# A change to a kernel

A Trainium2 kernel in raw Bass. Each change is traced through the code before it is run; then its result is given, and at the end why.

## The inputs

From the reference program:

~~~python
kernel_name = 'mk_flamingo_gated_d1_seqx_r2_9a2bf4'
~~~

The reference program's inputs, by name, type and shape:

~~~text
x: float32 [2, 2048, 512]
ctx_512: float32 [2, 128, 256]
g_xattn: float32 [1]
g_ffn: float32 [1]
L0_xattn_Wq: float32 [512, 512]
L0_xattn_bq: float32 [512]
L0_xattn_Wk: float32 [256, 512]
L0_xattn_bk: float32 [512]
L0_xattn_Wv: float32 [256, 512]
L0_xattn_bv: float32 [512]
L0_xattn_Wo: float32 [512, 512]
L0_xattn_bo: float32 [512]
L0_ffn_ln_gamma: float32 [512]
L0_ffn_ln_beta: float32 [512]
L0_ffn_router_w: float32 [8, 512]
L0_ffn_w12: float32 [8, 4096, 512]
L0_ffn_w3: float32 [8, 512, 2048]
~~~

## The kernel

This version passes the check below. Parts that the changes do not touch are left out, as marked.

~~~python
import concourse.bass as bass
from concourse import mybir
from contextlib import ExitStack
def flamingo_gated_layer(
    nc: bass.Bass,
    x: bass.AP,
    ctx_img: bass.AP,
    g_xattn: bass.AP,
    g_ffn: bass.AP,
    Wq: bass.AP,
    bq: bass.AP,
    Wk: bass.AP,
# ... lines 13 to 23 left out
):
    fp32, f32r = mybir.dt.float32, mybir.dt.float32r
    i32, u32 = mybir.dt.int32, mybir.dt.uint32
# ... lines 27 to 29 left out
    P = 128
    B, S, D = x.shape
    LKV, DI = ctx_img.shape[1], ctx_img.shape[2]
    H = 16
    DK = D // H
    SCALE = float(DK) ** -0.5
    E, F2, _ = w12.shape
    F = F2 // 2
    TOPK = 2
    T = B * S
    CAP = -(-T * TOPK * 5 // (4 * E))
    EPS = 1e-5
    CLAMP = 10000.0
    KD = D // P
    KI = DI // P
    HG = H // KD
    TB = 2 * P
    NB = T // TB
    NBB = NB // B
    NT = CAP // P
    SB = 2 * P
    NSB = CAP // SB
    FC = 2 * P
    NCH = F // FC
    NU12 = 2 * FC // P
    NU3 = FC // P
# ... lines 56 to 62 stand in the diff
    with ExitStack() as whole:
        def sem(name):
            return whole.enter_context(nc.semaphore(name))
        stepped = {name: sem(f"stepped_{name}") for name in ("pool", "dve", "sp")}
        def wait_apart(eng, name, semaphore, value):
# ... lines 68 to 73 stand in the diff
                return stage.enter_context(nc.sbuf_tensor(name, shape, dt))
            upper = sb("upper", [P, P])
            ones = sb("ones", [P, P])
            zeros = sb("zeros", [P, 2 * ROW])
            expert_id = sb("expert_id", [P, E])
            neg_half = sb("neg_half", [P, 2])
            tok_count = sb("tok_count", [P, 2])
# ... lines 81 to 83 left out
            bv_row = sb("bv_row", [1, D])
            gamma_b = sb("gamma_b", [P, D])
# ... lines 86 to 88 left out
            wq_hi, wq_lo = (sb(f"wq_{h}", [P, KD, D], f32r) for h in ("hi", "lo"))
            wo_hi, wo_lo = (sb(f"wo_{h}", [P, KD, D], f32r) for h in ("hi", "lo"))
            k_hi, k_lo = ([sb(f"k_{h}{b}", [P, KD, HG * LKV], f32r) for b in range(B)] for h in ("hi", "lo"))
            v_hi, v_lo = ([sb(f"v_{h}{b}", [P, H, P], f32r) for b in range(B)] for h in ("hi", "lo"))
            xin = sb("xin", [P, 2, D])
            xT_hi, xT_lo = (sb(f"xT_{h}", [P, KD, TB], f32r) for h in ("hi", "lo"))
            qT_hi, qT_lo = (sb(f"qT_{h}", [P, KD, TB], f32r) for h in ("hi", "lo"))
            probs = [sb(f"probs{a}", [P, H, LKV]) for a in range(2)]
            pT_hi, pT_lo = (sb(f"pT_{h}", [P, H, TB], f32r) for h in ("hi", "lo"))
            aT_hi, aT_lo = (sb(f"aT_{h}", [P, KD, TB], f32r) for h in ("hi", "lo"))
# ... lines 99 to 117 left out
            chosen = sb("chosen", [P, 2, E])
            before = sb("before", [P, 2, E])
# ... lines 120 to 124 left out
            prep_loaded = sem("prep_loaded")
            consts_ready, prep_pe, prep_act, prep_dve, prep_pool = (
                sem(n) for n in ("consts_ready", "prep_pe", "prep_act", "prep_dve", "prep_pool"))
            zero_filled = sem("zero_filled")
            xin_loaded, xres_loaded, x1_stored = sem("xin_loaded"), sem("xres_loaded"), sem("x1_stored")
            w_ready, w_free = ([sem(f"{n}{i}") for i in range(2)] for n in ("w_ready", "w_free"))
            s_ready, s_free = sem("s_ready"), sem("s_free")
            pt_ready, pt_free = sem("pt_ready"), sem("pt_free")
            xhi_ready, qhi_ready, ahi_ready, pthi_ready = (
                sem(n) for n in ("xhi_ready", "qhi_ready", "ahi_ready", "pthi_ready"))
            max_ready, rs_ready, pn_ready = sem("max_ready"), sem("rs_ready"), sem("pn_ready")
            stats1_ready, rstd1_ready, xn_ready = sem("stats1_ready"), sem("rstd1_ready"), sem("xn_ready")
# ... lines 137 to 142 stand in the diff
            def unit(n, kind):
                if isinstance(n, int) and n == 0:
                    return {X: 2, Q: 3}[kind]
                at = 7 * n - 3 + kind
                if isinstance(n, int) and n >= NB - 1:
                    at = 7 * (NB - 1) - 3 + 5 * (n - NB + 1) + [V, O, N, L, C].index(kind)
                return at
            def steps(eng, step):
                step(0, 0, 0)
                step(1, 0, 0)
                with eng.Fori(2, NBB) as n:
# ... lines 154 to 161 left out
            with nc.Block() as block:
                @block.sync
                def _(sp):
                    def prep(dst, src, **kw):
                        sp.dma_start(dst, src, **kw).then_inc(prep_loaded, 16)
# ... lines 167 to 187 left out
                    sp.wait_ge(prep_pe, 2)
# ... lines 189 to 359 left out
                def _(dve):
# ... lines 361 to 365 left out
                    def settle():
                        wait_apart(dve, "dve", dve_done, state["base"] + state["k"])
# ... lines 368 to 463 left out
                    def step(n, b_s, b_v):
# ... lines 465 to 542 left out
                        if prior:
                            dve.wait_ge(chosen_ready, n)
                            for a in range(2):
                                dve.wait_ge(w_ready[a], unit(n, C) + 1)
                                nc.vector.tensor_tensor(prod[:, a, :, :], onehot[:, a, :, :],
                                                        bank[6 + a][:, 0:E].unsqueeze(1).to_broadcast([P, TOPK, E]),
                                                        ALU.mult).then_inc(w_free[a], 1)
# ... lines 550 to 567 left out
                            nc.vector.tensor_tensor(slot[:, :, :], slotf[:, :, :], over[:, :, :], ALU.add)\
                              .then_inc(slot_ready, 1)
                            done(nc.vector.tensor_scalar(tok_count[:, :], tok_count[:, :], float(-TB), None, ALU.add))
                        if has(n, 2):
                            stats1(n + 2)
                    def counted(n, b_s, b_v):
                        if isinstance(n, int) and n == 0:
                            step(n, b_s, b_v)
                            state["after0"] = state["base"] + state["k"]
                            return
                        late = max(0, n - (NB - 2)) if isinstance(n, int) else 0
                        state["base"], state["k"] = state["after0"] + PER_STEP * (n - 1) - STATS1 * late, 0
# ... lines 580 to 585 stand in the diff
                        n, at = 3 * len(pairs), 0
                        for (s_hi, s_lo), (m_hi, m_lo) in pairs:
                            for st, mv in ((s_hi, m_hi), (s_hi, m_lo), (s_lo, m_hi)):
                                last = nc.tensor.matmul(out_ap, st, mv, start=(at == 0), stop=(at == n - 1))
                                at += 1
                        return last
                    pe.wait_ge(prep_loaded, 16 * N_PREP)
                    pe.wait_ge(consts_ready, 2)
                    for b in range(B):
                        for k in range(KI):
                            nc.tensor.transpose(bank[b][:, k * P:(k + 1) * P], row[:, b, k * P:(k + 1) * P], ident[:, :])
                    for k in range(KD):
                        a, c = divmod(k, KD // 2)
                        last = nc.tensor.transpose(bank[2][:, k * E:(k + 1) * E],
                                                   row[0:E, a, DI + c * P:DI + (c + 1) * P], ident[0:E, 0:E])
                    last.then_inc(prep_pe, 1)
                    pe.wait_ge(prep_dve, 1)
                    ctxT = xnT
                    for b in range(B):
# ... lines 605 to 610 left out
                        last = nc.tensor.matmul(bank[6 + b][:, :], ones[0:1, :], bv_row[:, :], start=False, stop=True)
                    last.then_inc(prep_pe, 1)
                    pe.wait_ge(prep_dve, 3)
                    def transposes_x(blk, at):
                        pe.wait_ge(xn_ready, 2 * blk + 2)
                        for i in range(2):
                            if at is not None:
                                pe.wait_ge(w_free[i], at)
                            for kk in range(2):
                                for a in range(2):
                                    last = nc.tensor.transpose(bank[6 + i][:, kk * TB + a * P:kk * TB + (a + 1) * P],
                                                               xin[:, a, (2 * i + kk) * P:(2 * i + kk + 1) * P], ident[:, :])
                            last.then_inc(w_ready[i], 1)
                    def queries(blk, at):
                        pe.wait_ge(w_free[0], at)
                        pe.wait_ge(w_free[1], at)
                        for m in range(KD):
# ... lines 628 to 631 left out
                            if m % 2:
                                last.then_inc(w_ready[i], 1)
# ... lines 634 to 650 left out
                    def step(n, b_s, b_v):
# ... lines 652 to 657 left out
                        if prior:
                            pe.wait_ge(pt_free, 8 * n)
                            for i in range(2):
# ... lines 661 to 666 left out
                                last.then_inc(w_ready[i], 1)
# ... lines 668 to 684 left out
                        if prior:
                            for a in range(2):
                                pe.wait_ge(row_ready, 2 * (n - 1) + a + 1)
                                pe.wait_ge(w_free[a], unit(n, N))
                                for k in range(KD):
                                    last = nc.tensor.transpose(bank[6 + a][:, k * P:(k + 1) * P],
                                                               row[:, a, k * P:(k + 1) * P], ident[:, :])
                                last.then_inc(w_ready[a], 1)
                            for a in range(2):
                                pe.wait_ge(w_free[a], unit(n, L))
                                for k in range(KD):
                                    last = nc.tensor.matmul(bank[6 + a][:, 0:E], xnT[:, a, k, :], rwT[:, k, :],
                                                            start=(k == 0), stop=(k == KD - 1))
                                last.then_inc(w_ready[a], 1)
                        if has(n, 0):
                            probs_T(n, 1)
                        if prior:
                            pe.wait_ge(chosen_ready, n)
                            for a in range(2):
                                pe.wait_ge(w_free[a], unit(n, C))
                                nc.tensor.matmul(bank[6 + a][:, 0:E], upper[:, :], chosen[:, a, :], start=True, stop=False)
# ... lines 706 to 711 stand in the diff
            raw12 = [sb(f"raw12_{i}", [P, NU12, D]) for i in range(2)]
# ... lines 713 to 769 stand in the diff
                    def load_weights(e, c, par):
                        src12 = w12.rearrange("e (h c r p) d -> h e c p r d", h=2, c=NCH, p=P)
                        for half in range(2):
                            sp.dma_start(raw12[par][:, half * NU3:(half + 1) * NU3, :],
                                         src12[half, bass.ds(e, 1), c, :, :, :].rearrange("e p r d -> (e p) r d"))\
                              .then_inc(raw12_loaded[par], 16)
                        src3 = w3.rearrange("e (k p) (c f) -> e c p k f", p=P, f=FC)[bass.ds(e, 1), c, :, :, :]
                        sp.dma_start(raw3[par][:, :, :], src3.rearrange("e p k f -> (e p) k f"))\
                          .then_inc(raw3_loaded[par], 16)
                    load_weights(0, 0, 0)
# ... lines 780 to 923 stand in the diff
                        n, at = 3 * len(pairs), 0
                        for (s_hi, s_lo), (m_hi, m_lo) in pairs:
                            for st, mv in ((s_hi, m_hi), (s_hi, m_lo), (s_lo, m_hi)):
# ... lines 927 to 1012 stand in the diff
_OUTS = [((2, 2048, 512), 'float32')]
def kernel(**inputs):
    import numpy as _np
    import concourse.bacc as _bacc
    from concourse import mybir as _mybir
    from concourse.bass_utils import run_bass_kernel_spmd as _run
    nc = _bacc.Bacc("TRN2", target_bir_lowering=False, num_devices=1)
    arrays, args = {}, []
    for name in _INS:
        a = _np.ascontiguousarray(inputs[name])
        arrays[f"in_{name}_dram"] = a
        args.append(nc.dram_tensor(f"in_{name}_dram", a.shape, _mybir.dt.from_np(a.dtype), kind="ExternalInput").ap())
    for i, (shape, dtype) in enumerate(_OUTS):
        dt = _mybir.dt.from_np(_np.dtype(dtype))
        args.append(nc.dram_tensor(f"out_{i}_dram", shape, dt, kind="ExternalOutput").ap())
# ... lines 1028 to 1030 left out
~~~

## The check

Each version is built for the chip and then run in the instruction-level simulator with its race detector on. The run must end, and the outputs must be finite and agree with the reference within bounds. A version can fail by a data race, a semaphore race, a deadlock, NaN or inf, wrong values, a read of memory that it has not written, or a refusal by the build. The simulator fills memory that was never written with NaN and refuses most reads of bytes that still belong to an earlier tile.

## Change 1, to the kernel above

~~~diff
--- before.py
+++ after.py
@@ -56,7 +56,6 @@
     NU = NU12 + NU3
     ROW = D + 8
     C_TOK, C_W0, C_W1, C_IDX = D, D + 1, D + 2, D + 3
-    XR = 5
     x_tok = x.rearrange("b s d -> (b s) d")
     out_tok = out.rearrange("b s d -> (b s) d")
     xbuf = nc.dram_tensor("expert_rows", [E * CAP, ROW], fp32, kind="Internal").ap()
@@ -68,6 +67,7 @@
             eng.wait_ge(semaphore, value)
             eng.sem_inc(stepped[name], 1)
         ident = whole.enter_context(nc.sbuf_tensor("ident", [P, P], fp32))
+        counts = whole.enter_context(nc.sbuf_tensor("counts", [1, E], i32))
         bank = [whole.enter_context(nc.psum_tensor(f"bank{i}", [P, 512], fp32)) for i in range(8)]
         with ExitStack() as stage:
             def sb(name, shape, dt=fp32):
@@ -137,6 +137,7 @@
             stats2_ready, rstd2_ready, row_ready = sem("stats2_ready"), sem("rstd2_ready"), sem("row_ready")
             xb_ready, gap_ready, e1_ready = sem("xb_ready"), sem("gap_ready"), sem("e1_ready")
             chosen_ready, slot_ready, scattered = sem("chosen_ready"), sem("slot_ready"), sem("scattered")
+            sums_ready, counts_ready = sem("sums_ready"), sem("counts_ready")
             dve_done, pool_done = sem("dve_done"), sem("pool_done")
             N_PREP = 14
             V, X, O, Q, N, L, C = range(7)
@@ -580,6 +581,10 @@
                         step(n, b_s, b_v)
                         assert state["k"] == PER_STEP - (0 if has(n, 2) else STATS1), state["k"]
                     steps(dve, counted)
+                    settle()
+                    nc.vector.tensor_copy(chosen[:, 0, :], before[:, 0, :]).then_inc(sums_ready, 1)
+                    dve.wait_ge(counts_ready, 1)
+                    nc.vector.tensor_copy(counts[:, :], bank[0][0:1, 0:E])
                 @block.tensor
                 def _(pe):
                     def passes(out_ap, pairs):
@@ -706,6 +711,8 @@
                                 nc.tensor.matmul(bank[6 + a][:, 0:E], ones[:, :], before[:, a, :], start=False, stop=True)\
                                   .then_inc(w_ready[a], 1)
                     steps(pe, step)
+                    pe.wait_ge(sums_ready, 1)
+                    nc.tensor.matmul(bank[0][:, 0:E], ones[:, :], chosen[:, 0, :], start=True, stop=True).then_inc(counts_ready, 1)
         with ExitStack() as stage:
             def sb(name, shape, dt=fp32):
                 return stage.enter_context(nc.sbuf_tensor(name, shape, dt))
@@ -713,57 +720,82 @@
             raw3 = [sb(f"raw3_{i}", [P, KD, FC]) for i in range(2)]
             w12_hi, w12_lo = ([sb(f"w12_{h}{i}", [P, KD, NU12, P], f32r) for i in range(2)] for h in ("hi", "lo"))
             w3_hi, w3_lo = ([sb(f"w3_{h}{i}", [P, NU3, D], f32r) for i in range(2)] for h in ("hi", "lo"))
-            xrow = [sb(f"xrow{i}", [P, D]) for i in range(XR)]
+            xrow = sb("xrow", [P, NT, ROW])
             xT_hi, xT_lo = (sb(f"slotsT_{h}", [P, KD, CAP], f32r) for h in ("hi", "lo"))
             silu = [sb(f"silu{i}", [P, SB]) for i in range(2)]
             h32 = [sb(f"h32_{i}", [P, SB]) for i in range(2)]
-            h_hi, h_lo = ([sb(f"h_{h}{i}", [P, NU3, SB], f32r) for i in range(2)] for h in ("hi", "lo"))
+            h_hi, h_lo = ([sb(f"h_{h}{i}", [P, NU3, SB], f32r) for i in range(3)] for h in ("hi", "lo"))
             yacc = sb("yacc", [P, NT, D])
             yout = sb("yout", [P, NT, D])
-            meta = sb("meta", [P, NT, 4])
             first_is_e = sb("first_is_e", [P, NT])
             wdiff = sb("wdiff", [P, NT])
             wslot = sb("wslot", [P, NT])
             token = sb("token", [P, NT], i32)
             e_now = sb("e_now", [P, 1])
             raw12_loaded, raw3_loaded = ([sem(f"{n}_loaded{i}") for i in range(2)] for n in ("raw12", "raw3"))
-            xrow_loaded = [sem(f"xrow_loaded{i}") for i in range(XR)]
-            tp_ready = sem("tp_ready")
-            whi_ready, wlo_ready = sem("whi_ready"), sem("wlo_ready")
-            xThi_ready, xTlo_ready = sem("slotsT_hi_ready"), sem("slotsT_lo_ready")
+            xrow_loaded = sem("xrow_loaded")
+            tp_ready, hi_done, lo_done = sem("tp_ready"), sem("hi_done"), sem("lo_done")
             g_ready, u_ready = sem("g_ready"), sem("u_ready")
             silu_ready, h32_ready = sem("silu_ready"), sem("h32_ready")
             hhi_ready, hlo_ready = sem("hhi_ready"), sem("hlo_ready")
             y_ready, y_added = sem("y_ready"), sem("y_added")
             yout_ready, yout_free = sem("yout_ready"), sem("yout_free")
-            meta_loaded, weights_ready, added = sem("meta_loaded"), sem("weights_ready"), sem("added")
-            idx_done = sem("idx_done")
+            weights_ready, added, idx_done = sem("weights_ready"), sem("added"), sem("idx_done")
             GB, UB, YB, TBK = bank[0:2], bank[2:4], bank[4:6], bank[6:8]
             STEPS = NSB * NU3
+            BT = SB // P
             UNITS = NU * NCH + NT
-            ECH = E * NCH
-            def chunk_order(c):
-                order = []
-                for s in range(NSB):
-                    for j in range(NU3):
-                        order.append(("G1", s, j))
-                        if s == 0:
-                            order += [("U", 2 * j, 0), ("U", 2 * j + 1, 0)]
-                        if s == 1:
-                            order.append(("U", NU12 + j, 0))
-                    if c == NCH - 1:
-                        order += [("X", 2 * s, 0), ("X", 2 * s + 1, 0)]
-                    if s:
-                        order.append(("G2", s - 1, 0))
-                order.append(("G2", NSB - 1, 0))
-                return order
-            steps_before = lambda e, c: (e * NCH + c) * STEPS
-            tiles_before = lambda e, c: (e * NCH + c) * NT
-            def tp_at(e, c, u=None, t=None):
-                at = NU + NT + e * UNITS + c * NU
-                if t is None:
-                    return at + u + (2 if c == NCH - 1 and u >= NU12 else 0)
-                return at + t + (NU12 if t < 2 else NU)
+            hbuf = lambda s: 0 if s == 0 else 1 + s % 2
+            def blocks(eng, n_e, g1, g2, skip, end):
+                g1(0)
+                def level(s):
+                    def tail():
+                        if s < NSB:
+                            skip(s, NSB - s)
+                        g2(0, max(0, s - 2))
+                        if s > 1:
+                            g2(s - 1, s - 1)
+                        if s < NSB:
+                            end(s, NSB - s)
+                    if s == NSB:
+                        tail()
+                        return
+                    with eng.If(n_e > s * SB):
+                        g1(s)
+                        if s >= 2:
+                            g2(s - 1, s - 2)
+                        level(s + 1)
+                    with eng.Else():
+                        tail()
+                level(1)
+            def experts(eng, chunk):
+                with eng.Fori(0, E) as e:
+                    n_e = eng.value_load(counts[0:1, bass.ds(e, 1)], min_val=0, max_val=T)
+                    chunk(e, 0, 0, 0, n_e, True, False)
+                    with eng.Fori(0, NCH // 2 - 1) as pair:
+                        for i in (1, 2):
+                            chunk(e, pair * 2 + i, i % 2, pair + 1, n_e, False, False)
+                    chunk(e, NCH - 1, (NCH - 1) % 2, NCH // 2, n_e, False, True)
+            steps_before = lambda e, c: e * (NCH * STEPS) + c * STEPS
+            tiles_before = lambda e, c: e * (NCH * NT) + c * NT
+            units_ahead = NU + BT
+            def units_before(e, c, first):
+                return e * UNITS + units_ahead if first else e * UNITS + c * NU + (units_ahead + NT - BT)
+            def slots_at(t):
+                return NU12 + (t if t < BT else t - BT)
+            def w3_at(u, first, last):
+                return u + (NT - BT if first else BT if last else 0)
+            def units_of(s, j, first, last):
+                units = []
+                if s == 0:
+                    units += [("U", u, u) for u in (2 * j, 2 * j + 1)]
+                    if j == NU3 - 1 and (first or last):
+                        units += [("X", t, slots_at(t)) for t in (range(BT, 2 * BT) if first else range(BT))]
+                elif first and s < NSB - 1:
+                    t = BT * (s + 1) + j
+                    units.append(("X", t, slots_at(t)))
+                return units
+            ahead = [("U", u) for u in range(NU12)] + [("X", t) for t in range(BT)] + [("U", u) for u in range(NU12, NU)]
             with nc.Block() as block:
                 @block.sync
                 def _(sp):
@@ -780,144 +812,158 @@
                     load_weights(0, 1, 1)
                     with sp.Fori(0, E - 1) as e:
                         for c in range(NCH):
-                            sp.wait_ge(whi_ready, (e * NCH + c + 1) * NU)
+                            sp.wait_ge(lo_done, units_before(e, c, c == 0))
                             load_weights(e + (c + 2) // NCH, (c + 2) % NCH, c % 2)
                     for c in range(NCH - 1):
-                        sp.wait_ge(whi_ready, ((E - 1) * NCH + c + 1) * NU)
+                        sp.wait_ge(lo_done, units_before(E - 1, c, c == 0))
                         load_weights(E - 1 if c + 2 < NCH else 0, (c + 2) % NCH, c % 2)
                 @block.gpsimd
                 def _(pool):
-                    def load_slots(e, t):
-                        r = t % XR
-                        pool.dma_start(xrow[r][:, :], xbuf[bass.ds(e * CAP + t * P, P), 0:D]).then_inc(xrow_loaded[r], 16)
+                    def load_slots(e):
+                        pool.dma_start(xrow[:, :, :], xbuf[bass.ds(e * CAP, CAP), :].rearrange("(t p) c -> p t c", p=P))\
+                            .then_inc(xrow_loaded, 16)
                     nc.gpsimd.memset(e_now[:, :], 0.0).then_inc(idx_done, 1)
-                    pool.sem_inc(yout_free, NT)
-                    for t in range(NT):
-                        if t >= XR:
-                            wait_apart(pool, "pool", xTlo_ready, t - XR + 1)
-                        load_slots(0, t)
+                    pool.sem_inc(yout_free, 1)
+                    load_slots(0)
                     def expert(e, nxt):
-                        pool.dma_start(meta[:, :, :],
-                                       xbuf[bass.ds(e * CAP, CAP), D:D + 4].rearrange("(t p) c -> p t c", p=P))\
-                            .then_inc(meta_loaded, 16)
-                        wait_apart(pool, "pool", xTlo_ready, NT * (e + 1))
-                        for t in range(XR):
-                            load_slots(nxt, t)
-                        wait_apart(pool, "pool", meta_loaded, 16 * (e + 1))
+                        n_e = pool.value_load(counts[0:1, bass.ds(e, 1)], min_val=0, max_val=T)
+                        wait_apart(pool, "pool", xrow_loaded, 16 * (e + 1))
                         wait_apart(pool, "pool", idx_done, 3 * e + 1)
-                        nc.gpsimd.tensor_scalar(token[:, :], meta[:, :, 0], -1.0, float(T), ALU.mult, ALU.add)
-                        nc.gpsimd.tensor_scalar(first_is_e[:, :], meta[:, :, 3], e_now[:, 0:1], None, ALU.is_equal)
-                        nc.gpsimd.tensor_tensor(wdiff[:, :], meta[:, :, 1], meta[:, :, 2], ALU.subtract).then_inc(idx_done, 1)
+                        nc.gpsimd.tensor_scalar(token[:, :], xrow[:, :, C_TOK], -1.0, float(T), ALU.mult, ALU.add)
+                        nc.gpsimd.tensor_scalar(first_is_e[:, :], xrow[:, :, C_IDX], e_now[:, 0:1], None, ALU.is_equal)
+                        nc.gpsimd.tensor_tensor(wdiff[:, :], xrow[:, :, C_W0], xrow[:, :, C_W1], ALU.subtract)\
+                          .then_inc(idx_done, 1)
                         pool.wait_ge(idx_done, 3 * e + 2)
                         nc.gpsimd.tensor_tensor(wdiff[:, :], wdiff[:, :], first_is_e[:, :], ALU.mult).then_inc(idx_done, 1)
                         pool.wait_ge(idx_done, 3 * e + 3)
-                        nc.gpsimd.tensor_tensor(wslot[:, :], wdiff[:, :], meta[:, :, 2], ALU.add).then_inc(weights_ready, 1)
+                        nc.gpsimd.tensor_tensor(wslot[:, :], wdiff[:, :], xrow[:, :, C_W1], ALU.add).then_inc(weights_ready, 1)
                         nc.gpsimd.tensor_scalar_add(e_now[:, :], e_now[:, :], 1.0).then_inc(idx_done, 1)
-                        for t in range(NT):
-                            if t < XR:
-                                wait_apart(pool, "pool", xTlo_ready, NT * (e + 1) + t + 1)
-                                load_slots(nxt, t + XR)
+                        wait_apart(pool, "pool", lo_done, units_before(e, 0, True) + NU12 + NT - BT)
                         wait_apart(pool, "pool", idx_done, 3 * e + 4)
-                        for t in range(NT):
-                            wait_apart(pool, "pool", yout_ready, NT * (e + 1) + t + 1)
+                        load_slots(nxt)
+                        def add_rows(t, rows):
                             nc.gpsimd.indirect_dma_start(
                                 out=out_tok, out_offset=bass.IndirectOffsetOnAxis(ap=token[:, t:t + 1], axis=0),
-                                in_=yout[:, t, :], in_offset=None, bounds_check=T - 1, oob_is_err=False,
+                                in_=yout[:, rows, :], in_offset=None, bounds_check=T - 1, oob_is_err=False,
                                 compute_op=ALU.add).then_inc(added, 16)
+                        def scatter(s, place):
+                            for tt in range(BT):
+                                wait_apart(pool, "pool", yout_ready, NT * (e + 1) + BT * place + tt + 1)
+                                add_rows(BT * s + tt, BT * s + tt)
+                        def end(s, left):
+                            pool.sem_inc(yout_ready, BT * left)
+                            for t in range(BT * s, NT):
+                                add_rows(t, 0)
+                        blocks(pool, n_e, lambda s: None, scatter, lambda s, left: None, end)
                         wait_apart(pool, "pool", added, 16 * NT * (e + 1))
-                        pool.sem_inc(yout_free, NT)
+                        pool.sem_inc(yout_free, 1)
                     with pool.Fori(0, E - 1) as e:
                         expert(e, e + 1)
                     expert(E - 1, 0)
                 @block.scalar
                 def _(act):
-                    def w_hi(par, u, at):
+                    def hi_half(kind, i, par, at):
                         act.wait_ge(tp_ready, at + 1)
-                        if u < NU12:
-                            dst, src = w12_hi[par][:, :, u, :], TBK[u % 2][:, :].rearrange("p (k f) -> p k f", k=KD)
+                        src = TBK[i % 2][:, :]
+                        if kind == "X":
+                            dst, src = xT_hi[:, :, i * P:(i + 1) * P], src.rearrange("p (k t) -> p k t", k=KD)
+                        elif i < NU12:
+                            dst, src = w12_hi[par][:, :, i, :], src.rearrange("p (k f) -> p k f", k=KD)
                         else:
-                            dst, src = w3_hi[par][:, u - NU12, :], TBK[u % 2][:, :]
-                        nc.scalar.copy(dst, src).then_inc(whi_ready, 1)
-                    def slots_hi(t, at):
-                        act.wait_ge(tp_ready, at + 1)
-                        nc.scalar.copy(xT_hi[:, :, t * P:(t + 1) * P], TBK[t % 2][:, :].rearrange("p (k t) -> p k t", k=KD))\
-                          .then_inc(xThi_ready, 1)
+                            dst = w3_hi[par][:, i - NU12, :]
+                        nc.scalar.copy(dst, src).then_inc(hi_done, 1)
                     act.sem_inc(yout_ready, NT)
-                    for u in range(NU):
-                        w_hi(0, u, u)
-                    for t in range(NT):
-                        slots_hi(t, NU + t)
-                    with act.Fori(0, E) as e:
-                        for c in range(NCH):
-                            for what, i, j in chunk_order(c):
-                                q = i * NU3 + j
-                                if what == "G1":
-                                    at = steps_before(e, c) + q
-                                    act.wait_ge(g_ready, at + 1)
-                                    if c or q >= 2:
-                                        act.wait_ge(h32_ready, at - 1)
-                                    nc.scalar.activation(silu[q % 2][:, :], GB[q % 2][:, 0:SB], ACT.Silu).then_inc(silu_ready, 1)
-                                    act.wait_ge(h32_ready, at + 1)
-                                    nc.scalar.copy(h_hi[i % 2][:, j, :], h32[q % 2][:, :]).then_inc(hhi_ready, 1)
-                                elif what == "U":
-                                    w_hi((c + 1) % 2, i, tp_at(e, c, u=i))
-                                elif what == "X":
-                                    slots_hi(i, tp_at(e, c, t=i))
-                                elif c == NCH - 1:
-                                    if i == 0:
-                                        act.wait_ge(weights_ready, e + 1)
-                                        act.wait_ge(yout_free, NT * (e + 1))
-                                    for t in (2 * i, 2 * i + 1):
-                                        act.wait_ge(y_added, tiles_before(e, c) + t + 3)
-                                        nc.scalar.activation(yout[:, t, :], yacc[:, t, :], ACT.Copy,
-                                                             scale=wslot[:, t:t + 1]).then_inc(yout_ready, 1)
+                    for at, (kind, i) in enumerate(ahead):
+                        hi_half(kind, i, 0, at)
+                    def chunk(e, c, par, half, n_e, first, last):
+                        units = units_before(e, c, first)
+                        def g1(s):
+                            for j in range(NU3):
+                                q = s * NU3 + j
+                                at = steps_before(e, c) + q
+                                act.wait_ge(g_ready, at + 1)
+                                nc.scalar.activation(silu[q % 2][:, :], GB[q % 2][:, 0:SB], ACT.Silu).then_inc(silu_ready, 1)
+                                act.wait_ge(h32_ready, at + 1)
+                                nc.scalar.copy(h_hi[hbuf(s)][:, j, :], h32[q % 2][:, :]).then_inc(hhi_ready, 1)
+                                for kind, i, place in units_of(s, j, first, last):
+                                    hi_half(kind, i, 1 - par, units + place)
+                        def g2(s, place):
+                            if last:
+                                if place == 0:
+                                    act.wait_ge(weights_ready, e + 1)
+                                    act.wait_ge(yout_free, e + 1)
+                                for tt in range(BT):
+                                    t = BT * s + tt
+                                    act.wait_ge(y_added, tiles_before(e, c) + BT * place + tt + 3)
+                                    nc.scalar.activation(yout[:, t, :], yacc[:, t, :], ACT.Copy,
+                                                         scale=wslot[:, t:t + 1]).then_inc(yout_ready, 1)
+                        def skip(s, left):
+                            act.sem_inc(g_ready, NU3 * left)
+                            act.sem_inc(h32_ready, NU3 * left)
+                            if first and left > 1:
+                                act.sem_inc(tp_ready, BT * (left - 1))
+                        blocks(act, n_e, g1, g2, skip, lambda s, left: None)
+                        for u in range(NU12, NU):
+                            hi_half("U", u, 1 - par, units + w3_at(u, first, last))
+                    experts(act, chunk)
                 @block.vector
                 def _(dve):
-                    def w_lo(par, u, count):
-                        dve.wait_ge(whi_ready, count)
-                        if u < NU12:
-                            dst, src = w12_lo[par][:, :, u, :], TBK[u % 2][:, :].rearrange("p (k f) -> p k f", k=KD)
-                            hi = w12_hi[par][:, :, u, :]
+                    def lo_half(kind, i, par, at):
+                        dve.wait_ge(hi_done, at + 1)
+                        src = TBK[i % 2][:, :]
+                        if kind == "X":
+                            cols = slice(i * P, (i + 1) * P)
+                            dst, hi, src = xT_lo[:, :, cols], xT_hi[:, :, cols], src.rearrange("p (k t) -> p k t", k=KD)
+                        elif i < NU12:
+                            dst, hi, src = w12_lo[par][:, :, i, :], w12_hi[par][:, :, i, :], src.rearrange("p (k f) -> p k f", k=KD)
                         else:
-                            dst, src, hi = w3_lo[par][:, u - NU12, :], TBK[u % 2][:, :], w3_hi[par][:, u - NU12, :]
-                        nc.vector.tensor_tensor(dst, src, hi.bitcast(fp32), ALU.subtract).then_inc(wlo_ready, 1)
-                    def slots_lo(t, count):
-                        dve.wait_ge(xThi_ready, count)
-                        cols = slice(t * P, (t + 1) * P)
-                        nc.vector.tensor_tensor(xT_lo[:, :, cols], TBK[t % 2][:, :].rearrange("p (k t) -> p k t", k=KD),
-                                                xT_hi[:, :, cols].bitcast(fp32), ALU.subtract).then_inc(xTlo_ready, 1)
-                    dve.sem_inc(y_added, 2)
-                    for u in range(NU):
-                        w_lo(0, u, u + 1)
-                    for t in range(NT):
-                        slots_lo(t, t + 1)
-                    with dve.Fori(0, E) as e:
-                        for c in range(NCH):
-                            for what, i, j in chunk_order(c):
-                                q = i * NU3 + j
-                                if what == "G1":
-                                    at = steps_before(e, c) + q
-                                    dve.wait_ge(u_ready, at + 1)
-                                    dve.wait_ge(silu_ready, at + 1)
-                                    nc.vector.tensor_tensor(h32[q % 2][:, :], silu[q % 2][:, :], UB[q % 2][:, 0:SB], ALU.mult)\
-                                      .then_inc(h32_ready, 1)
-                                    dve.wait_ge(hhi_ready, at + 1)
-                                    nc.vector.tensor_tensor(h_lo[i % 2][:, j, :], h32[q % 2][:, :],
-                                                            h_hi[i % 2][:, j, :].bitcast(fp32), ALU.subtract).then_inc(hlo_ready, 1)
-                                elif what == "U":
-                                    w_lo((c + 1) % 2, i, (e * NCH + c + 1) * NU + i + 1)
-                                elif what == "X":
-                                    slots_lo(i, NT * (e + 1) + i + 1)
+                            dst, hi = w3_lo[par][:, i - NU12, :], w3_hi[par][:, i - NU12, :]
+                        nc.vector.tensor_tensor(dst, src, hi.bitcast(fp32), ALU.subtract).then_inc(lo_done, 1)
+                    dve.sem_inc(y_added, BT)
+                    for at, (kind, i) in enumerate(ahead):
+                        lo_half(kind, i, 0, at)
+                    def chunk(e, c, par, half, n_e, first, last):
+                        units = units_before(e, c, first)
+                        def g1(s):
+                            for j in range(NU3):
+                                q = s * NU3 + j
+                                at = steps_before(e, c) + q
+                                dve.wait_ge(u_ready, at + 1)
+                                dve.wait_ge(silu_ready, at + 1)
+                                nc.vector.tensor_tensor(h32[q % 2][:, :], silu[q % 2][:, :], UB[q % 2][:, 0:SB], ALU.mult)\
+                                  .then_inc(h32_ready, 1)
+                                dve.wait_ge(hhi_ready, at + 1)
+                                nc.vector.tensor_tensor(h_lo[hbuf(s)][:, j, :], h32[q % 2][:, :],
+                                                        h_hi[hbuf(s)][:, j, :].bitcast(fp32), ALU.subtract).then_inc(hlo_ready, 1)
+                                for kind, i, place in units_of(s, j, first, last):
+                                    lo_half(kind, i, 1 - par, units + place)
+                        def g2(s, place):
+                            for tt in range(BT):
+                                t = BT * s + tt
+                                dve.wait_ge(y_ready, tiles_before(e, c) + BT * place + tt + 1)
+                                if first:
+                                    dve.wait_ge(yout_ready, NT * (e + 1))
+                                    nc.vector.tensor_copy(yacc[:, t, :], YB[tt][:, :]).then_inc(y_added, 1)
                                 else:
-                                    for t in (2 * i, 2 * i + 1):
-                                        dve.wait_ge(y_ready, tiles_before(e, c) + t + 1)
-                                        if c == 0:
-                                            dve.wait_ge(yout_ready, NT * e + t + 1)
-                                            nc.vector.tensor_copy(yacc[:, t, :], YB[t % 2][:, :]).then_inc(y_added, 1)
-                                        else:
-                                            dve.wait_ge(y_added, tiles_before(e, c) + t + 3 - NT)
-                                            nc.vector.tensor_tensor(yacc[:, t, :], YB[t % 2][:, :], yacc[:, t, :], ALU.add)\
-                                              .then_inc(y_added, 1)
+                                    dve.wait_ge(y_added, tiles_before(e, c) + BT)
+                                    nc.vector.tensor_tensor(yacc[:, t, :], YB[tt][:, :], yacc[:, t, :], ALU.add)\
+                                      .then_inc(y_added, 1)
+                        def skip(s, left):
+                            dve.sem_inc(u_ready, NU3 * left)
+                            dve.sem_inc(silu_ready, NU3 * left)
+                            dve.sem_inc(hhi_ready, NU3 * left)
+                            if first and left > 1:
+                                dve.sem_inc(hi_done, BT * (left - 1))
+                                dve.wait_ge(lo_done, units + NU12 + BT * s)
+                                dve.sem_inc(lo_done, BT * (left - 1))
+                        def end(s, left):
+                            dve.sem_inc(y_ready, BT * left)
+                            dve.wait_ge(y_added, tiles_before(e, c) + BT + BT * s)
+                            dve.sem_inc(y_added, BT * left)
+                        blocks(dve, n_e, g1, g2, skip, end)
+                        for u in range(NU12, NU):
+                            lo_half("U", u, 1 - par, units + w3_at(u, first, last))
+                    experts(dve, chunk)
                 @block.tensor
                 def _(pe):
                     def passes(out_ap, pairs):
@@ -927,86 +973,66 @@
                                 last = nc.tensor.matmul(out_ap, st, mv, start=(at == 0), stop=(at == n - 1))
                                 at += 1
                         return last
-                    def weight_unit(par, u):
+                    def transpose_unit(kind, i, par, at):
+                        if not isinstance(at, int) or at >= 2:
+                            pe.wait_ge(lo_done, at - 1)
                         for k in range(KD):
-                            src = raw12[par][:, u, k * P:(k + 1) * P] if u < NU12 else \
-                                raw3[par][:, k, (u - NU12) * P:(u - NU12 + 1) * P]
-                            last = nc.tensor.transpose(TBK[u % 2][:, k * P:(k + 1) * P], src, ident[:, :])
-                        last.then_inc(tp_ready, 1)
-                    def slot_unit(t):
-                        for k in range(KD):
-                            last = nc.tensor.transpose(TBK[t % 2][:, k * P:(k + 1) * P],
-                                                       xrow[t % XR][:, k * P:(k + 1) * P], ident[:, :])
+                            if kind == "X":
+                                src = xrow[:, i, k * P:(k + 1) * P]
+                            elif i < NU12:
+                                src = raw12[par][:, i, k * P:(k + 1) * P]
+                            else:
+                                src = raw3[par][:, k, (i - NU12) * P:(i - NU12 + 1) * P]
+                            last = nc.tensor.transpose(TBK[i % 2][:, k * P:(k + 1) * P], src, ident[:, :])
                         last.then_inc(tp_ready, 1)
                     pe.wait_ge(raw12_loaded[0], 32)
                     pe.wait_ge(raw3_loaded[0], 16)
-                    for u in range(NU):
-                        if u >= 2:
-                            pe.wait_ge(wlo_ready, u - 1)
-                        weight_unit(0, u)
-                    for t in range(NT):
-                        if t < 2:
-                            pe.wait_ge(wlo_ready, NU - 1 + t)
-                        else:
-                            pe.wait_ge(xTlo_ready, t - 1)
-                        pe.wait_ge(xrow_loaded[t % XR], 16 * (t // XR + 1))
-                        slot_unit(t)
-                    with pe.Fori(0, E) as e:
-                        for c in range(NCH):
-                            par = c % 2
-                            order = chunk_order(c)
-                            units = [w for w in order if w[0] in "UX"]
-                            for what, i, j in order:
-                                q = i * NU3 + j
-                                if what == "G1":
-                                    at = steps_before(e, c) + q
-                                    if q == 0:
-                                        pe.wait_ge(wlo_ready, (e * NCH + c) * NU + NU12)
-                                    if c == 0 and j == 0:
-                                        pe.wait_ge(xTlo_ready, NT * e + 2 * i + 2)
-                                    slots = slice(i * SB, (i + 1) * SB)
-                                    moving = [(xT_hi[:, k, slots], xT_lo[:, k, slots]) for k in range(KD)]
-                                    stat = lambda r: [(w12_hi[par][:, k, r, :], w12_lo[par][:, k, r, :]) for k in range(KD)]
-                                    if c or q >= 2:
-                                        pe.wait_ge(silu_ready, at - 1)
-                                    passes(GB[q % 2][:, 0:SB], list(zip(stat(j), moving))).then_inc(g_ready, 1)
-                                    if c or q >= 2:
-                                        pe.wait_ge(h32_ready, at - 1)
-                                    passes(UB[q % 2][:, 0:SB], list(zip(stat(NU3 + j), moving))).then_inc(u_ready, 1)
-                                elif what in "UX":
-                                    n = units.index((what, i, j))
-                                    if n >= 2:
-                                        k0, i0, _ = units[n - 2]
-                                    elif c:
-                                        k0, i0 = "U", n - 2
-                                    else:
-                                        k0, i0 = None, None
-                                    if k0 == "U":
-                                        pe.wait_ge(wlo_ready, (e * NCH + c + 1) * NU + i0 + 1)
-                                    elif k0 == "X":
-                                        pe.wait_ge(xTlo_ready, NT * (e + 1) + i0 + 1)
-                                    else:
-                                        pe.wait_ge(xTlo_ready, NT * (e + 1) - 1 + n)
-                                    if what == "U":
-                                        if i == 0:
-                                            pe.wait_ge(raw12_loaded[(c + 1) % 2], 32 * (e * (NCH // 2) + (c + 1) // 2 + 1))
-                                        if i == NU12:
-                                            pe.wait_ge(raw3_loaded[(c + 1) % 2], 16 * (e * (NCH // 2) + (c + 1) // 2 + 1))
-                                        weight_unit((c + 1) % 2, i)
-                                    else:
-                                        pe.wait_ge(xrow_loaded[i % XR], 16 * ((e + 1) * (NT // XR) + i // XR + 1))
-                                        slot_unit(i)
-                                else:
-                                    pe.wait_ge(hlo_ready, steps_before(e, c) + (i + 1) * NU3)
-                                    if i == 0:
-                                        pe.wait_ge(wlo_ready, (e * NCH + c + 1) * NU)
-                                    for tt in range(2):
-                                        t = 2 * i + tt
-                                        pe.wait_ge(y_added, tiles_before(e, c) + t + 1)
-                                        cols = slice(tt * P, (tt + 1) * P)
-                                        passes(YB[tt][:, :], [((h_hi[i % 2][:, f, cols], h_lo[i % 2][:, f, cols]),
-                                                               (w3_hi[par][:, f, :], w3_lo[par][:, f, :]))
-                                                              for f in range(NU3)]).then_inc(y_ready, 1)
+                    pe.wait_ge(xrow_loaded, 16)
+                    for at, (kind, i) in enumerate(ahead):
+                        transpose_unit(kind, i, 0, at)
+                    def chunk(e, c, par, half, n_e, first, last):
+                        units = units_before(e, c, first)
+                        loads = e * (NCH // 2) + half + 1
+                        def g1(s):
+                            stat = lambda r: [(w12_hi[par][:, k, r, :], w12_lo[par][:, k, r, :]) for k in range(KD)]
+                            slots = slice(s * SB, (s + 1) * SB)
+                            moving = [(xT_hi[:, k, slots], xT_lo[:, k, slots]) for k in range(KD)]
+                            if s == 0:
+                                pe.wait_ge(lo_done, units - NU3)
+                            elif first:
+                                pe.wait_ge(lo_done, units + slots_at(BT * s + BT - 1) + 1)
+                            for j in range(NU3):
+                                q = s * NU3 + j
+                                at = steps_before(e, c) + q
+                                if not first or q >= 2:
+                                    pe.wait_ge(silu_ready, at - 1)
+                                passes(GB[q % 2][:, 0:SB], list(zip(stat(j), moving))).then_inc(g_ready, 1)
+                                if not first or q >= 2:
+                                    pe.wait_ge(h32_ready, at - 1)
+                                passes(UB[q % 2][:, 0:SB], list(zip(stat(NU3 + j), moving))).then_inc(u_ready, 1)
+                                for kind, i, place in units_of(s, j, first, last):
+                                    if kind == "U" and i == 0:
+                                        pe.wait_ge(raw12_loaded[1 - par], 32 * loads)
+                                    if kind == "X" and i == 0:
+                                        pe.wait_ge(xrow_loaded, 16 * (e + 2))
+                                    transpose_unit(kind, i, 1 - par, units + place)
+                        def g2(s, place):
+                            pe.wait_ge(hlo_ready, steps_before(e, c) + (s + 1) * NU3)
+                            if place == 0:
+                                pe.wait_ge(lo_done, units)
+                            for tt in range(BT):
+                                pe.wait_ge(y_added, tiles_before(e, c) + BT * place + tt + 1)
+                                cols = slice(tt * P, (tt + 1) * P)
+                                passes(YB[tt][:, :], [((h_hi[hbuf(s)][:, f, cols], h_lo[hbuf(s)][:, f, cols]),
+                                                       (w3_hi[par][:, f, :], w3_lo[par][:, f, :]))
+                                                      for f in range(NU3)]).then_inc(y_ready, 1)
+                        def end(s, left):
+                            pe.sem_inc(hlo_ready, NU3 * left)
+                        blocks(pe, n_e, g1, g2, lambda s, left: None, end)
+                        pe.wait_ge(raw3_loaded[1 - par], 16 * loads)
+                        for u in range(NU12, NU):
+                            transpose_unit("U", u, 1 - par, units + w3_at(u, first, last))
+                    experts(pe, chunk)
 _INS = ['x', 'ctx_512', 'g_xattn', 'g_ffn', 'L0_xattn_Wq', 'L0_xattn_bq', 'L0_xattn_Wk', 'L0_xattn_bk', 'L0_xattn_Wv',
         'L0_xattn_bv', 'L0_xattn_Wo', 'L0_xattn_bo', 'L0_ffn_ln_gamma', 'L0_ffn_ln_beta', 'L0_ffn_router_w',
         'L0_ffn_w12', 'L0_ffn_w3']
~~~

### Trace

1. Hunks in order.
 - `XR` goes.
 - `counts` [1,E] i32 is added in SBUF for the whole kernel.
 - Two stage-1 semaphores come in, `sums_ready` and `counts_ready`.
 - DVE gets a tail: settle, copy `before` into `chosen`, copy `bank[0]` into `counts`. PE gets one matmul into `bank[0]`.
 - Stage 2: `xrow` becomes one [P,NT,ROW] tile, `meta` goes, and `h_hi`/`h_lo` have three buffers.
 - `hi_done`/`lo_done` replace four semaphores, and `xrow_loaded` becomes a single one.
 - `blocks` nests If/Else on `n_e`; `experts` loops over e and chunk pairs.
 - SP waits on `lo_done`. Pool, ACT, DVE and PE bodies are rewritten, with `skip`/`end` adding the missing semaphore counts.

2. Sizes. T=4096 and D=512, so KD=4. The removed `xrow_loaded` arithmetic fits E=8, which gives CAP=1280, NT=10, NSB=5, NU12=4, NU3=2, NU=6, BT=2, STEPS=10. Stage 2 per partition: raw 24576, w12 32768, w3 16384, xrow 20800, xT 40960, silu and h32 4096, h 12288, yacc and yout 40960, small tiles about 700. That is about 193500 B against the Trainium skill's roughly 208 KiB usable. It fits. Stage 1 grows by a small tile, and its total cannot be formed.

3. Counts. Does the tail read finished data? `settle()` waits on `dve_done` before `before` is read. `chosen` was last read by PE's C matmuls, whose `w_ready` DVE already waited on, so overwriting it is ordered. PE waits on `sums_ready`, sums with `ones` over 128 partitions, and DVE waits on `counts_ready`. The PSUM read is fp32, and the cast to i32 is exact for such counts. The lines updating `before` are left out, so whether it includes the last block is not printed. The `counts` copy carries no increment; the next reader is in a later Block, across the same boundary over which stage memory is reused.

4. `blocks` order. Full case: g1(0),g1(1),g1(2),g2(1,0),g1(3),g2(2,1),g1(4),g2(3,2),g2(0,3),g2(4,4). With n_e ≤ 768, s=3: g1(0..2),g2(1,0), skip(3,2), g2(0,1), g2(2,2), end(3,2). Places run 0,1,2,… in each case. Does `hbuf` collide? Blocks 1 and 3 use buffer 2; 2 and 4 use buffer 1. ACT writes block 3 after `g_ready` of a matmul issued behind g2(1), and the Trainium skill says matmuls complete in program order. Closed.

5. Unit numbering. Ahead: U0-3, X0-1, U4-5, giving 8. First chunk: U0-3 at 0-3, X2..X9 at 4-11, w3 at 12-13, so 14. Middle: 6. Last: U0-3, X0-1, w3 at 6-7, so 8. Sum 14+6(NCH-2)+8 = 6·NCH+10 = UNITS. `units_before` for c=1 gives 22 = 8+14, and the next expert starts at (e+1)·UNITS+8, which matches. The bank is i%2 and alternates throughout; PE's wait `lo_done, at - 1` means the unit two earlier is consumed. Closed.

6. Skip in the first chunk. At s=3, X2..X7 ran, so `lo_done` is units+10 and left-1=1 adds 2. DVE waits `units + NU12 + BT * s` = units+10 before its `sem_inc`, so its asynchronous increments are in. PE's w3 at place 12 needs units+11, reached only after the skip. At s=4, left=1, all eight X units ran and nothing is added. Closed.

7. Weight loads. For c=2·pair+1, `loads` is e·NCH/2+pair+2, the count for chunk 2·pair+2 in raw[0]; i=2 needs the same count in raw[1]; the last chunk needs (e+1)·NCH/2+1 in raw[0]. SP refills raw[c%2] after `units_before(e,c)`, which includes chunk c's w3. Overwriting w12[1-par] follows a transpose issued behind chunk c-1's matmuls. `xT` block 0 is rewritten only after g1(0) of the last chunk. Closed.

8. `xrow`. Pool reloads after `lo_done` reaches +12 (all X2..X9, or their skipped counts) and after `idx_done` 3e+4, behind its own reads. PE waits 16·(e+2) before X0. For e=7 that is 144 = 16·9, and nine loads are issued. Closed.

9. G/U steps. ACT lost its wait `h32_ready, at - 1`. Can `silu` be overwritten early? ACT waited for h32 of the previous step, and so of the one before it. Closed. In the first chunk PE skips the silu/h32 waits for q<2; the preceding g2's `hlo_ready` wait covered every real step. Closed.

10. Skipped counts with two incrementing engines.
 - `silu_ready`: DVE adds after having waited for all real ones. The next ACT increment follows PE's wait `at - 1`=base+9 (real at most 8). After a last chunk, it follows ACT's own `y_added` waits, met by DVE adds after its skip.
 - `h32_ready` and `hhi_ready`: the next owner's increment follows the skipping engine's next operation.
 - `u_ready`: a middle chunk is ordered by the same silu wait. After a last chunk with s≥2, PE's place-1 wait tiles+3 needs a DVE add issued behind the skip. With s=1 nothing prints an order, but average load is 1024 rows per expert.
 - `g_ready`: can PE's next G increment arrive before ACT's `sem_inc`? Yes, nothing orders them. Can that satisfy a wait wrongly? ACT's earlier waits precede the `hlo_ready` PE needed, and ACT's next wait follows its own addition. So the count reached is the right one. `tp_ready` behaves alike. This remains the loosest place.

11. y path. `y_added` starts at 2; PE's place p, tt waits tiles+2p+tt+1, which frees YB[tt]. DVE's `end` adds `y_ready`, waits tiles+2+2s, then fills `y_added`; PE's next g2 needs base+11, behind both. The first chunk overwrites `yacc` after `yout_ready` NT·(e+1), covering ACT's reads and Pool's filler. PE's `hlo_ready` filler follows its wait for 2s. Closed.

12. Pool scatter. Real tiles wait at their places. The skipped tiles send `yout[:, 0, :]` with tokens T from zero-filled rows, which `bounds_check=T - 1` drops; `yout` row 0 was written because g2(0) always runs. `added` gets NT increments of 16 in every branch. `yout_free` is 1 at the start and +1 per expert, matching ACT's e+1. No wait cycle appears: Pool's `weights_ready` precedes its `lo_done` wait.

13. Weighing. No certain fault was met. The riskiest new accesses are the semaphores with two incrementing engines, above all `g_ready`; `act.sem_inc(g_ready, NU3 * left)` standing before ACT's own next wait closes the value. The remaining risk is a stricter reading of those increments by the race detector, plus the unseen update of `before`. The forecast is that the version passes.

Verdict before the run: it passes the check (chance of passing: 66 in 100).

### Result

The version passed the check.

## Why change 1 passed

A near version failed with a semaphore race:

~~~text
SemaphoreRace: PE (I-7260) increments semaphore 149:tp_ready from 369 to 370 and is not ordered after Pool (I-4466)'s wait for it >= 368, which can be met by Activation (I-5132) (incremented it to 368) and also by this update: on hardware the wait may pass after either.
~~~

From that version to this one:

~~~diff
--- before.py
+++ after.py
@@ -813,8 +813,8 @@
                     with sp.Fori(0, E - 1) as e:
                         for c in range(NCH):
-                            sp.wait_ge(tp_ready, units_before(e, c, c == 0))
+                            sp.wait_ge(lo_done, units_before(e, c, c == 0))
                             load_weights(e + (c + 2) // NCH, (c + 2) % NCH, c % 2)
                     for c in range(NCH - 1):
-                        sp.wait_ge(tp_ready, units_before(E - 1, c, c == 0))
+                        sp.wait_ge(lo_done, units_before(E - 1, c, c == 0))
                         load_weights(E - 1 if c + 2 < NCH else 0, (c + 2) % NCH, c % 2)
                 @block.gpsimd
@@ -839,5 +839,5 @@
                         nc.gpsimd.tensor_tensor(wslot[:, :], wdiff[:, :], xrow[:, :, C_W1], ALU.add).then_inc(weights_ready, 1)
                         nc.gpsimd.tensor_scalar_add(e_now[:, :], e_now[:, :], 1.0).then_inc(idx_done, 1)
-                        wait_apart(pool, "pool", tp_ready, units_before(e, 0, True) + NU12 + NT - BT)
+                        wait_apart(pool, "pool", lo_done, units_before(e, 0, True) + NU12 + NT - BT)
                         wait_apart(pool, "pool", idx_done, 3 * e + 4)
                         load_slots(nxt)
~~~

The change lets idle engines stand in for skipped blocks, so some semaphores gain a second incrementing engine. `tp_ready` is one: PE's `last.then_inc(tp_ready, 1)` and ACT's `act.sem_inc(tp_ready, BT * (left - 1))`, with nothing making PE's w3 transposes wait for ACT's fill.

Here only ACT waits on `tp_ready`, and its later waits stand behind its own fill.

The near version put Pool and SP on it. Pool's value is e·UNITS+20. With NCH=8 (inferred), UNITS is 58, and e=6 gives 348+20 = 368, the value in the message. That is the end of slot places 4 to 11; the w3 places 12 and 13 make 369 and 370. So I-7260 is likely the second w3 transpose, and I-5132 ACT's fill.

The rule behind the message: an update that can also meet a wait must be ordered after that wait or after the increments that the wait counted.

The passing wait, `wait_apart(pool, "pool", lo_done, units_before(e, 0, True) + NU12 + NT - BT)`, uses a semaphore that DVE alone increments. DVE orders its fill by `dve.wait_ge(lo_done, units + NU12 + BT * s)`. SP's waits moved likewise; the message names only Pool's wait, so whether SP's would also race on `tp_ready` is not shown.

On a chip. No chip run of this version is shown, and a pass in the simulator leaves that open.

The trace in hindsight. The forecast was right. Step 10 decided it, with steps 6 and 8 supplying the `lo_done` wait and Pool's use of it. Step 10 holds one false reason: "PE's place-1 wait tiles+3 needs a DVE add issued behind the skip", said for s≥2. It is true for s=2. For s=3, g2(1,0) stands before the skip, so the ordering wait is place 2, tiles+5; for s=4 it is place 3, tiles+7. The order still exists.

The trace dismissed `tp_ready` with "behaves alike" and never listed its waiters, which is what separates the near version. The pass settles the `g_ready` and `tp_ready` doubts for the detector on this input; the `u_ready` case with s=1 stays not run as far as printed. Step 3's `before` update rests on left-out lines.

To carry over. When a skipped branch is paid for by a second engine's `sem_inc`, list every engine that waits on that semaphore; a third engine's wait needs a count whose later increments are ordered, such as one incremented by a single engine that waits before its fill.
